# GRU recurrence feeding a routed eight-expert gated feed-forward layer with residual

A Trainium2 kernel in raw Bass, and a series of changes to it. Each change is traced through the code, then its result is given.

The fp32 operands of the large matmuls are scaled by powers of two and split into an fp16 high half and an fp16 remainder, and these matmuls sum three half products (`PROD`). The tensor engine runs `recur(t)` for 256 steps and fills the time between steps with input-gate matmuls (34 per step while `t < TB`) and later with feed-forward matmuls (28 per step). The vector and scalar engines run the gate arithmetic, write the state halves to two alternating `hst` buffers, and `keep` copies them into `hb`, one buffer per block of 32 steps. Input-gate sums of later blocks go through `gi_d` in DRAM by way of four `ev` buffers. Explicit semaphores with counted increments order all engines and transfers, and one byte arena `arena` holds all SBUF buffers.

## The inputs

The reference program's inputs, by name, type and shape:

~~~text
x: float32 [8, 256, 512]
cond_2048: float32 [8, 512]
L0_cond_W_ih: float32 [512, 1536]
L0_cond_W_hh: float32 [512, 1536]
L0_cond_b_ih: float32 [1536]
L0_cond_b_hh: float32 [1536]
L0_ffn_w_gate: float32 [512, 8]
L0_ffn_w_gate_up: float32 [8, 512, 512]
L0_ffn_w_down: float32 [8, 256, 512]
L0_ffn_w_sh_gate_up: float32 [512, 2048]
L0_ffn_w_sh_down: float32 [1024, 512]
~~~

## The kernel

This version passes the check below. Parts that the changes do not touch are left out, as marked.

~~~python
from contextlib import ExitStack
import numpy as np
import concourse.bass as bass
from concourse import mybir
ALU = mybir.AluOpType
ACT = mybir.ActivationFunctionType
AX = mybir.AxisListType
F32 = mybir.dt.float32
F16 = mybir.dt.float16
U32 = mybir.dt.uint32
U8 = mybir.dt.uint8
P = 128
B, T, D = 8, 256, 512
KC = 4
E = 8
TB = 32
NBLK = T // TB
N = TB * B
SUB = 16
CH = 2048
SHIFT = 2
A_SH = 2.0 ** -64
A_RT = 2.0 ** -74
CB = 1024.0
ARENA = 212832
PROD = ((0, 0), (0, 1), (1, 0))
GI_QUOTA = 34
FFN_QUOTA = 28
EARLY = 9
NEV = 4
UNITS = [(n, n + 16 if n < 8 else n - 8) for n in range(24)]
def ffn_order():
    out, mm = [], 0
    for n, i in UNITS:
        if n == 1:
            mm += 24
            out.append(("logits", n, mm))
        if n == 7:
            mm += 2
            out.append(("ct", n, mm))
        mm += 24
        out.append(("gu", n, mm))
        if n >= 8 and n % 2 == 0:
            mm += 1
            out.append(("cb", n, mm))
        if n >= 2:
            mm += 12
            out.append(("down", n - 2, mm))
    for n in (22, 23):
        mm += 12
        out.append(("down", n, mm))
    return out, mm
ORDER, BLOCK_MM = ffn_order()
LAG = 8
def adaln_ffn(nc, x, h0, wih, whh, bih, bhh, wr, wgu, wd, ident, iota, y):
    with ExitStack() as ctx:
        arena = ctx.enter_context(nc.sbuf_tensor("arena", [P, ARENA], U8))
        gi_d = nc.dram_tensor("gi_scratch", [NBLK, P, 12, N], F32)
        def psum(name):
            return ctx.enter_context(nc.psum_tensor(name, [P, 512], F32))
        def sem(name):
            return ctx.enter_context(nc.semaphore(name))
        def sems(name, n):
            return [sem(f"{name}{k}") for k in range(n)]
        def view(off, n, dt):
            size = 2 if dt == F16 else 4
            return arena[:, off:off + n * size].bitcast(dt)
        def need(e, s, v):
            if v > 0:
                e.wait_ge(s, v)
# ... lines 71 to 74 left out
        W_HH, W_GU, W_D, W_IH = 0, 12, 60, 72
        X_MAX = W_GU + SHIFT + 16
        D_MAX = W_GU + SHIFT + 32
        U0 = 87 * CH
        def raw(slot, n):
            return view(slot * CH, n * 512, F32)
        def half(slot, part):
            return view(slot * CH + part * 1024, 512, F16)
        gi_2 = view(U0 + 8192, 3072, F32).rearrange("p (s f n) -> p s f n", s=2, f=12)
        hb = [view(U0 + 4096 * k, 2048, F16).rearrange("p (s c n) -> p s c n", s=2, c=KC) for k in range(2)]
        gi = [view(U0 + 8192 + 6144 * k, 1536, F32).rearrange("p (f n) -> p f n", f=12) for k in range(2)]
        xy = view(U0 + 20480, 1024, F32).rearrange("p (c n) -> p c n", c=KC)
        xp_raw = U0 + 20480
        XS = [U0 + 4096, U0 + 24576]
        ev = [view(o, 256, F32) for o in (71 * CH, 71 * CH + 1024, 86 * CH, 86 * CH + 1024)]
        X = [view(o, 256, F32) for o in (U0 + 24576, U0 + 25600, 86 * CH)]
        AH = [view(o, 512, F16).rearrange("p (s n) -> p s n", s=2) for o in (U0 + 26624, U0 + 27648, 86 * CH + 1024)]
        g0 = U0 + 28672
        Tt = view(g0, 576, F32).rearrange("p (f m) -> p f m", f=12)
        g0 += 2304
        Hs, zh, qq, zc = [view(g0 + 128 * k, 32, F32) for k in range(4)]
        h0f = qq
        g0 += 512
        Uv = view(g0, 96, F32)
        g0 += 384
        c0 = g0
        idf = view(c0, 128, F32)
        cT = view(c0, 256, F16)
        idh = view(c0 + 512, 128, F16)
        sc = view(c0 + 768, 32, F32)
        iot = view(c0 + 896, 8, F32)
        bi = view(c0 + 928, 12, F32)
        bh = view(c0 + 976, 12, F32)
        bs = view(c0 + 1024, 12, F32)
        wr_h = view(c0 + 1072, 64, F16).rearrange("p (s n) -> p s n", s=2)
        hst = [view(c0 + 1200 + 384 * k, 192, F16).rearrange("p (c q n) -> p c q n", q=6, c=KC) for k in range(2)]
        mx = view(c0 + 1968, 48, F32)
        gcol = view(c0 + 2160, 16, F32)
        rt = view(c0 + 2224, 128, F32)
        wr_raw = rt[:, 0:32]
        cmb = view(c0 + 1968, 32, F16).rearrange("p (t s e) -> p t s e", t=2, s=2)
        idx = view(c0 + 2032, 16, U32)
        sel = view(c0 + 2736, 8, F16)
        assert c0 + 2752 <= ARENA
        def x_raw(k):
            return view(xp_raw + CH * k, 512, F32)
        def x_half(p, k, part):
            return view(XS[p % 2] + CH * k + 1024 * part, 512, F16)
        def of_block(a, b):
            return a[:, 1024 * b:1024 * (b + 1)].rearrange("p (c n) -> p c n", c=KC)
        def c3(a):
            return a.rearrange("p (c b) -> p c b", b=B)
        def col(k):
            return sc[:, k:k + 1]
        Tin = Tt.rearrange("p f (i m) -> p f m i", i=3)
        U3 = c3(Uv)
        Ur, Uz, Un = Uv[:, 0:32], Uv[:, 32:64], Uv[:, 64:96]
        whv = [[view((W_HH + c * 3) * CH, 3 * 1024, F16)
                .rearrange("p (g s c k) -> p g s c k", g=3, s=2, c=KC)[:, :, part] for part in range(2)]
               for c in range(KC)]
        (PX0, PIH, PHH, PR, PH, PX1, PX, PGU, PD) = range(9)
        SX0, SIH, SHH, SR, SH_, SX1, SX, SGU, SD = range(10, 19)
        (C_SH, C_TR, C_TN, C_GI0, C_GI1, C_GI, C_IR, C_MIR, C_TG, C_OUT, C_T0, C_T1) = range(20, 32)
        C_NH = 9
        ld_id, ld_small = sem("ld_id"), sem("ld_small")
        ld_ih, ld_hh, ld_xrest, ld_dmax = sems("ld_ih", 2), sems("ld_hh", 2), sems("ld_xrest", 2), sems("ld_dmax", 2)
        ld_xp = sem("ld_xp")
        ld_gu, ld_early, ld_late = sems("ld_gu", 6), sems("ld_early", 2), sems("ld_late", 3)
        ld_gi, ld_xy, st_y = sems("ld_gi", 2), sem("ld_xy"), sem("st_y")
        st_gi = sems("st_gi", NEV)
        ih_sum, hh_sum, x_sum, d_sum, gu_max = sem("ih_sum"), sem("hh_sum"), sem("x_sum"), sem("d_sum"), sem("gu_max")
        spread_cols, spread_in, spread_max, spread_out, scaled = (
            sem("spread_cols"), sem("spread_in"), sem("spread_max"), sem("spread_out"), sem("scaled"))
        v_chain = sem("v_chain")
        ih_hi, ih_lo, hh_hi, hh_lo, x_hi, x_lo = (sem(s) for s in ("ih_hi", "ih_lo", "hh_hi", "hh_lo", "x_hi", "x_lo"))
        gu_hi, gu_lo, d_hi, d_lo = (sem(s) for s in ("gu_hi", "gu_lo", "d_hi", "d_lo"))
        gi_mm, gi_ev_a, gi_ev_v, bias_ready, h_start, router_w = (
            sem(s) for s in ("gi_mm", "gi_ev_a", "gi_ev_v", "bias_ready", "h_start", "router_w"))
        step_mm, tr_r, tr_zn, red_r, red_zn, g_q, g_w, g_zc, g_zh, g_m, g_H, g_hi, g_lo = (
            sem(s) for s in ("step_mm", "tr_r", "tr_zn", "red_r", "red_zn", "g_q", "g_w", "g_zc", "g_zh", "g_m",
# ... lines 155 to 160 left out
        def gi_piece_of(s):
            return (s * SUB * B) // N
        def gi_step(n):
            return (12 * (n - 12) + 12 + LAG) // GI_QUOTA
        def ffn_events(t):
            lo, hi = FFN_QUOTA * (t - TB), FFN_QUOTA * (t - TB + 1)
            if t >= T:
                lo, hi = FFN_QUOTA * (T - TB), 10 ** 6
            return [(b, kind, n) for b in range(NBLK) for kind, n, mm in ORDER if lo <= BLOCK_MM * b + mm + LAG < hi]
        X_STEP = {p: max(0, (144 * (p - 1)) // GI_QUOTA - 3) for p in range(2, NBLK)}
        ROUTER_STAGES = 3
        block = ctx.enter_context(nc.Block())
        @block.sync
        def _(e):
            def load(out, in_, s):
                e.dma_start(out, in_).then_inc(s, 16)
            def piece(w, dst, first, n, s):
                load(raw(dst, n), w[:, 512 * first:512 * (first + n)], s)
            def load_x(p):
                need(e, x_lo, 2 * p)
                load(view(xp_raw, 1024, F32), x[:, 1024 * p:1024 * (p + 1)], ld_xp)
# ... lines 182 to 190 left out
            for q in range(2):
                piece(x, X_MAX + 6 * q, 4 + 6 * q, 6, ld_xrest[q])
            for q in range(2):
                piece(wd, D_MAX + 8 * q, EARLY + 8 * q, (8, 7)[q], ld_dmax[q])
            for q in range(2):
                piece(wgu, W_GU + SHIFT + 8 * q, 8 * q, 8, ld_gu[q])
            e.wait_ge(hh_sum, 1)
            for q in range(2):
                piece(wd, W_D + SHIFT + 5 * q, 5 * q, (5, 4)[q], ld_early[q])
            e.wait_ge(x_sum, 6)
            for q in range(2, 4):
                piece(wgu, W_GU + SHIFT + 8 * q, 8 * q, 8, ld_gu[q])
            load_x(2)
            def load_gi(s):
                off, p = (s * SUB * B) % N, gi_piece_of(s)
                for k in range(NEV):
                    e.wait_ge(st_gi[k], 16 * 3 * p)
                e.wait_ge(g_w, SUB * (s - 1))
                load(gi[s % 2], gi_d[p, :, :, off:off + SUB * B], ld_gi[s % 2])
            for n in range(12, 12 * NBLK):
                if n % 12 == 0 and 2 < n // 12 + 1 < NBLK:
                    load_x(n // 12 + 1)
                e.wait_ge(gi_ev_a, n - 5)
                e.dma_start(gi_d[n // 12, :, n % 12, :], ev[n % NEV]).then_inc(st_gi[n % NEV], 16)
                if n == 38:
                    e.wait_ge(d_sum, 8)
                    for q in range(4, 6):
                        piece(wgu, W_GU + SHIFT + 8 * q, 8 * q, 8, ld_gu[q])
                if n == 72:
                    load_gi(2)
# ... lines 221 to 247 left out
        def _(e):
            def spread_cross(r, k0, nk):
                e.wait_ge(spread_cols, r)
                need(e, ld_id, 16)
                e.matmul(psM[0:nk, 0:128], gcol[:, k0:k0 + nk], idf[:, :], start=True, stop=True).then_inc(spread_in, 1)
            def spread_back(r, nk):
                e.wait_ge(spread_max, r)
                e.matmul(psM[:, 0:nk], mx[0:nk, 40:41].broadcast_to([nk, 128]), idf[0:nk, 0:nk],
                         start=True, stop=True).then_inc(spread_out, 1)
# ... lines 257 to 276 left out
            def all_gates():
                for n in range(12, 12 * NBLK):
                    yield from gates_of(n)
            def logits(b):
                hh = hb[b % 2]
                e.wait_ge(kept, TB * (b + 1))
                e.wait_ge(router_w, 1)
                e.wait_ge(scaled, 4)
                need(e, f_cb, 16 * b)
                for tc in range(2):
                    for c in range(KC):
                        for i, (ph, pw) in enumerate(PROD):
                            r = e.matmul(psM[:, tc * 8:tc * 8 + 8], hh[:, 1 - ph, c, tc * 128:tc * 128 + 128],
                                         wr_h[:, pw, c * 8:c * 8 + 8],
                                         start=(c == 0 and i == 0), stop=(c == KC - 1 and i == 2))
                            if tc == 1 and c == KC - 1 and i == 2:
                                r.then_inc(logit_mm, 1)
                            yield
            def combine_t(b):
                e.wait_ge(combine, b + 1)
                for tc in range(2):
                    r = e.matmul(psM[0:16, 128 * tc:128 * tc + 128], cmb[:, tc].rearrange("p s e -> p (s e)"), idh,
                                 start=True, stop=True)
                    if tc == 1:
                        r.then_inc(ct_mm, 1)
                    yield
            def combine_b(b, ex):
                e.wait_ge(ct_kept, b + 1)
                need(e, f_cb, 16 * b + 2 * ex)
                e.matmul(psM[:, 0:N], sel[0:16, ex:ex + 1].broadcast_to([16, 128]), cT[0:16, 0:N],
                         start=True, stop=True).then_inc(cb_mm, 1)
                yield
            def gate_and_up(b, n, i):
# ... lines 310 to 316 left out
                e.wait_ge(kept, TB * (b + 1))
                need(e, f_up2, u - 1)
                if b == 0 and n < 2:
                    e.wait_ge(gi_ev_a, 12 * NBLK - 6)
                for gu, (ex, o) in enumerate(cols):
                    if b == 0:
                        e.wait_ge(gu_lo, 4 * ex + 4)
                    for c in range(KC):
                        for j, (ph, pw) in enumerate(PROD):
                            r = e.matmul(psU[u % 2][:, 256 * gu:256 * gu + N], half(W_GU + ex * 4 + c, pw)[:, o:o + 128],
                                         hh[:, 1 - ph, c, 0:N], start=(c == 0 and j == 0), stop=(c == KC - 1 and j == 2))
                            if gu == 1 and c == KC - 1 and j == 2:
                                r.then_inc(gate_up, 1)
                            yield
            def down(b, n, i):
                u, d = 24 * b + n, (i - 16) % 24
                e.wait_ge(f_lo, u + 1)
                if b == 0:
                    e.wait_ge(d_lo, d + 1)
                for hc in range(4):
                    if n == 0:
                        need(e, f_out, 4 * (b - 1) + hc + 1)
                    for j, (pa, pw) in enumerate(PROD):
                        r = e.matmul(psD[hc][:, 0:N], half(W_D + d, pw)[:, hc * 128:hc * 128 + 128], AH[u % 3][:, pa, 0:N],
                                     start=(n == 0 and j == 0), stop=(n == 23 and j == 2))
                        if hc == 3 and j == 2:
                            r.then_inc(down_mm, 1)
                        yield
            def all_ffn():
                for b in range(NBLK):
                    for kind, n, _ in ORDER:
                        i = UNITS[n][1]
                        if kind == "logits":
                            yield from logits(b)
                        elif kind == "gu":
                            yield from gate_and_up(b, n, i)
                        elif kind == "ct":
                            yield from combine_t(b)
                        elif kind == "cb":
                            yield from combine_b(b, i // 2)
                        else:
                            yield from down(b, n, i)
            def recur(t):
                prev = hst[(t + 1) % 2]
                if t == 0:
                    e.wait_ge(hh_lo, 12)
                    e.wait_ge(h_start, 1)
                else:
                    e.wait_ge(g_hi, t)
                for c in range(KC):
                    for j in range(4):
                        e.matmul(psG[32 * j:32 * j + 32, 0:384], prev[:, c, 2:6].rearrange("p q n -> p (q n)"),
                                 whv[c][1][:, :, :, 32 * j:32 * j + 32], start=(c == 0), stop=False,
                                 tile_position=(0, 32 * j))
                need(e, g_lo, t)
                for c in range(KC):
                    for j in range(4):
                        r = e.matmul(psG[32 * j:32 * j + 32, 0:384], prev[:, c, 0:4].rearrange("p q n -> p (q n)"),
                                     whv[c][0][:, :, :, 32 * j:32 * j + 32], start=False,
                                     stop=(c == KC - 1), tile_position=(0, 32 * j))
                r.then_inc(step_mm, 1)
            spread_cross(1, PX0, 2)
            spread_back(1, 2)
            for n in range(4):
                for _ in gates_of(n):
                    pass
            spread_cross(2, PHH, 4)
            spread_back(2, 4)
            for n in range(4, 12):
                for _ in gates_of(n):
                    pass
            gates, ffn = all_gates(), all_ffn()
            for t in range(T):
                recur(t)
                if t == 2:
                    spread_cross(3, PX, 1)
                if t == 3:
                    spread_back(3, 1)
                if t == 16:
                    spread_cross(4, PGU, 2)
                if t == 17:
                    spread_back(4, 2)
                if t < TB:
                    for _ in range(GI_QUOTA):
                        next(gates, None)
                else:
                    for _ in range(FFN_QUOTA):
                        next(ffn, None)
            for _ in ffn:
                pass
        @block.vector
        def _(e):
            chain = [0]
            def link(ins):
                ins.then_inc(v_chain, 1)
                chain[0] += 1
            def linked():
                need(e, v_chain, chain[0])
            def rowmax(out, in_):
                return e.tensor_reduce(out, in_, AX.X, ALU.max, apply_absolute_value=True)
            def floors(k0, nk):
                bits = sc[:, k0:k0 + nk].bitcast(U32)
                linked()
                link(e.tensor_scalar(bits, bits, 0x7F800000, None, ALU.bitwise_and))
                linked()
                link(e.reciprocal(sc[:, 10 + k0:10 + k0 + nk], sc[:, k0:k0 + nk]))
                linked()
                return e.tensor_scalar(sc[:, 10 + k0:10 + k0 + nk], sc[:, 10 + k0:10 + k0 + nk], 2.0 ** 14, None, ALU.mult)
            def spread_rows(r, nk):
                e.wait_ge(spread_in, r)
                e.tensor_reduce(mx[0:nk, 40:41], psM[0:nk, 0:128], AX.X, ALU.max).then_inc(spread_max, 1)
            def spread_scale(r, k0, nk):
                e.wait_ge(spread_out, r)
                link(e.tensor_scalar(sc[:, k0:k0 + nk], psM[:, 0:nk], 2.0 ** -40, None, ALU.max))
            def prod(out, a, b, k):
                linked()
                link(e.scalar_tensor_tensor(out=col(out), in0=col(a), scalar=k, in1=col(b), op0=ALU.mult, op1=ALU.mult))
            def low(src, hi, lo, scale, done_hi, v, done):
                e.wait_ge(done_hi, v)
                e.scalar_tensor_tensor(out=lo, in0=src, scalar=scale, in1=hi, op0=ALU.mult,
                                       op1=ALU.subtract).then_inc(done, 1)
            def low_ih(k):
                low(raw(W_IH + SHIFT + k, 1), half(W_IH + k, 0), half(W_IH + k, 1), col(SIH), ih_hi, k + 1, ih_lo)
            def low_hh(k):
                low(raw(W_HH + SHIFT + k, 1), half(W_HH + k, 0), half(W_HH + k, 1), col(SHH), hh_hi, k + 1, hh_lo)
            def low_x(p, k):
                low(x_raw(k), x_half(p, k, 0), x_half(p, k, 1), col((SX0, SX1, SX)[min(p, 2)]), x_hi, 2 * p + k + 1, x_lo)
            def gates_out(n):
                e.wait_ge(gi_mm, n + 1)
                e.wait_ge(bias_ready, 1)
                e.tensor_scalar(gi_2[:, :, n], gi_ps[n % 6][:, 0:N].rearrange("p (s n) -> p s n", s=2), col(C_GI0),
                                bs[:, n:n + 1], ALU.mult, ALU.add).then_inc(gi_ev_v, 1)
            for k in range(2):
                link(e.memset(hst[k], 0.0))
# ... lines 451 to 457 left out
            e.wait_ge(ih_sum, 1)
            rowmax(gcol[:, PIH:PIH + 1], mx[:, 41:44]).then_inc(spread_cols, 1)
            spread_rows(1, 2)
            spread_scale(1, PX0, 2)
# ... lines 462 to 477 left out
            e.wait_ge(ld_xp, 32)
            rowmax(gcol[:, PX1:PX1 + 1], view(xp_raw, 1024, F32)).then_inc(spread_cols, 1)
            spread_rows(2, 4)
            spread_scale(2, PHH, 4)
            linked()
            link(e.tensor_scalar(col(PH), col(PH), 1.0, None, ALU.max))
            floors(PHH, 4).then_inc(scaled, 1)
            e.wait_ge(scaled, 2)
            prod(C_SH, SHH, SH_, 1.0)
            prod(C_TN, PHH, PH, 2.0 ** -28)
            link(e.tensor_tensor(bs[:, 0:8], bi[:, 0:8], bh[:, 0:8], ALU.add))
            link(e.tensor_copy(bs[:, 8:12], bi[:, 8:12]))
            linked()
            link(e.tensor_scalar(bs, bs, col(C_SH), None, ALU.mult))
            linked()
            e.scalar_tensor_tensor(out=col(C_GI0), in0=col(C_T0), scalar=1.0, in1=col(C_SH),
                                   op0=ALU.mult, op1=ALU.mult).then_inc(bias_ready, 1)
            link(e.tensor_scalar(hst[1][:, :, 2], c3(h0f), col(SH_), None, ALU.mult))
            link(e.tensor_scalar(Hs, h0f, col(SH_), None, ALU.mult))
            linked()
            e.tensor_tensor(hst[1][:, :, 0], c3(Hs), hst[1][:, :, 2], ALU.subtract).then_inc(h_start, 1)
            link(e.tensor_scalar(bh, bh, col(C_SH), None, ALU.mult))
            link(e.tensor_scalar(col(C_NH), col(SH_), -0.5, None, ALU.mult))
            link(e.tensor_scalar(col(C_TR), col(C_TN), 0.5, None, ALU.mult))
            linked()
            e.tensor_copy(Tt[:, 8:12, 32:40], bh[:, 8:12].rearrange("p (c o) -> p c o", o=1)
                          .broadcast_to([P, KC, B])).then_inc(h_start, 1)
            for k in range(8, 12):
                low_ih(k)
# ... lines 507 to 513 left out
            e.scalar_tensor_tensor(out=col(C_GI1), in0=col(C_T0), scalar=1.0, in1=col(C_SH),
                                   op0=ALU.mult, op1=ALU.mult).then_inc(bias_ready, 1)
            prod(C_IR, PR, PH, 2.0 ** -28)
            prod(C_MIR, PR, PH, -(2.0 ** -28))
# ... lines 518 to 522 left out
            e.scalar_tensor_tensor(out=wr_h[:, 1], in0=wr_raw, scalar=col(SR), in1=wr_h[:, 0], op0=ALU.mult,
                                   op1=ALU.subtract).then_inc(router_w, 1)
            for k in range(2):
                low_x(1, k)
            def step(t):
                gt = gi[t // SUB % 2][:, :, (t % SUB) * B:(t % SUB) * B + B]
                new = hst[t % 2]
                e.wait_ge(step_mm, t + 1)
                if t == 0:
                    e.wait_ge(h_start, 2)
                e.transpose(Tt[:, 0:4, 0:32], psG[:, 0:128].rearrange("p (f m) -> p f m", m=32)).then_inc(tr_r, 1)
                e.wait_ge(placed, t + 1)
                e.transpose(Tt[:, 4:12, 0:32], psG[:, 128:384].rearrange("p (f m) -> p f m", m=32)).then_inc(tr_zn, 1)
                e.wait_ge(tr_r, t + 1)
                e.tensor_reduce(U3[:, 0:4], Tin[:, 0:4, 0:B], AX.X, ALU.add).then_inc(red_r, 1)
                e.wait_ge(tr_zn, t + 1)
                e.tensor_reduce(U3[:, 4:12], Tin[:, 4:12, 0:B], AX.X, ALU.add).then_inc(red_zn, 1)
                e.wait_ge(th_r, t + 1)
                e.wait_ge(red_zn, t + 1)
                e.scalar_tensor_tensor(out=qq, in0=Ur, scalar=1.0, in1=Un, op0=ALU.add, op1=ALU.mult).then_inc(g_q, 1)
                e.wait_ge(g_q, t + 1)
                e.scalar_tensor_tensor(out=c3(qq), in0=c3(qq), scalar=0.5, in1=gt[:, 8:12, :],
                                       op0=ALU.mult, op1=ALU.add).then_inc(g_w, 1)
                e.wait_ge(th_z, t + 1)
                e.tensor_scalar(zc, Uz, -1.0, col(C_NH), ALU.add, ALU.mult).then_inc(g_zc, 1)
                need(e, g_H, t)
                e.scalar_tensor_tensor(out=zh, in0=Uz, scalar=1.0, in1=Hs, op0=ALU.add, op1=ALU.mult).then_inc(g_zh, 1)
                e.wait_ge(th_n, t + 1)
                e.wait_ge(g_zc, t + 1)
                e.tensor_tensor(zc, zc, qq, ALU.mult).then_inc(g_m, 1)
                e.wait_ge(g_m, t + 1)
                e.wait_ge(g_zh, t + 1)
                e.scalar_tensor_tensor(out=Hs, in0=zh, scalar=0.5, in1=zc, op0=ALU.mult, op1=ALU.add).then_inc(g_H, 1)
                need(e, kept, t - 1)
                e.scalar_tensor_tensor(out=new[:, :, 2], in0=c3(zh), scalar=0.5, in1=c3(zc),
                                       op0=ALU.mult, op1=ALU.add).then_inc(g_hi, 1)
                e.wait_ge(g_H, t + 1)
                e.wait_ge(g_hi, t + 1)
                e.tensor_tensor(new[:, :, 0], c3(Hs), new[:, :, 2], ALU.subtract).then_inc(g_lo, 1)
            def maxima(k):
                e.wait_ge(ld_gu[k // 4], 16)
                rowmax(mx[:, k:k + 1], raw(W_GU + SHIFT + 2 * k, 2)).then_inc(gu_max, 1)
            def low_gu(k):
                low(raw(W_GU + SHIFT + k, 1), half(W_GU + k, 0), half(W_GU + k, 1), col(SGU), gu_hi, k + 1, gu_lo)
            def low_d(k):
                low(raw(W_D + SHIFT + k, 1), half(W_D + k, 0), half(W_D + k, 1), col(SD), d_hi, k + 1, d_lo)
            def setup(t):
                if t in X_STEP.values():
                    p = next(p for p in X_STEP if X_STEP[p] == t)
                    if t > 3:
                        for k in range(2):
                            low_x(p, k)
                if t == 1:
                    e.wait_ge(x_sum, 6)
                    rowmax(gcol[:, PX:PX + 1], gcol[:, 10:16]).then_inc(spread_cols, 1)
                if t == 3:
                    spread_rows(3, 1)
                    spread_scale(3, PX, 1)
                    floors(PX, 1).then_inc(scaled, 1)
                    e.wait_ge(scaled, 3)
                    prod(C_T0, PX, PIH, 2.0 ** -28)
                    linked()
                    e.scalar_tensor_tensor(out=col(C_GI), in0=col(C_T0), scalar=1.0, in1=col(C_SH),
                                           op0=ALU.mult, op1=ALU.mult).then_inc(bias_ready, 1)
                    for p in X_STEP:
                        if X_STEP[p] <= 3:
                            for k in range(2):
                                low_x(p, k)
                if t < 16:
                    for k in range(24 * t // 16, 24 * (t + 1) // 16):
                        maxima(k)
                if t == 16:
                    e.wait_ge(gu_max, 24)
                    e.wait_ge(d_sum, 13)
                    link(rowmax(gcol[:, PGU:PGU + 1], mx[:, 0:24]))
                    linked()
                    rowmax(gcol[:, PD:PD + 1], mx[:, 24:37]).then_inc(spread_cols, 1)
                if t == 17:
                    spread_rows(4, 2)
                    spread_scale(4, PGU, 2)
                    floors(PGU, 2).then_inc(scaled, 1)
                    e.wait_ge(scaled, 4)
                    prod(C_TG, PGU, PH, 2.0 ** -29)
                    prod(C_T0, PGU, PH, 2.0 ** 3)
                    prod(C_T1, C_T0, C_T0, 1.0)
                    prod(C_OUT, PD, C_T1, 2.0 ** -13)
                    linked()
                if 18 <= t < TB:
                    for k in range(48 * (t - 18) // 14, 48 * (t - 17) // 14):
                        low_gu(k)
                if TB <= t < TB + 24:
                    low_d(t - TB)
            TC = (slice(0, 8), slice(8, 16))
            m8, pr, p8, t1, t2 = (rt[:, 16 * k:16 * k + 16] for k in range(5))
            fi, w2, sm = rt[:, 80:96], rt[:, 96:112], rt[:, 112:128]
            def pair(a):
                return a.rearrange("p (t e) -> p t e", e=E)
            r_count = [0]
            def rlink(ins):
                ins.then_inc(r_chain, 1)
                r_count[0] += 1
            def rlinked():
                need(e, r_chain, r_count[0])
            def router(b, stage):
# ... lines 627 to 648 left out
                else:
# ... lines 650 to 664 left out
                    rlinked()
                    e.tensor_tensor(cmb[:, :, 1], pair(w2), cmb[:, :, 0], ALU.subtract).then_inc(combine, 1)
            def unit_low(u):
                x_, a_ = X[u % 3], AH[u % 3]
                e.wait_ge(f_hi, u + 1)
                e.tensor_tensor(a_[:, 1], x_, a_[:, 0], ALU.subtract).then_inc(f_lo, 1)
            waiting = []
            def unit_up(b, n):
# ... lines 673 to 675 left out
                e.scalar_tensor_tensor(out=x_, in0=x_, scalar=1.0, in1=ps[:, 0:N], op0=ALU.add,
                                       op1=ALU.mult).then_inc(f_up1, 1)
                if waiting:
                    unit_low(waiting.pop())
                e.wait_ge(f_up1, u + 1)
                e.scalar_tensor_tensor(out=x_, in0=x_, scalar=A_RT if i < 16 else A_SH, in1=ps[:, 256:256 + N],
                                       op0=ALU.mult, op1=ALU.mult).then_inc(f_up2, 1)
                if i < 16:
                    e.wait_ge(f_up2, u + 1)
                    e.wait_ge(cb_mm, 8 * b + i // 2 + 1)
                    e.tensor_tensor(x_, x_, psM[:, 0:N], ALU.mult).then_inc(f_cb, 1)
                waiting.append(u)
            def finish(b, hc):
                e.wait_ge(down_mm, 24 * b + 24)
                e.wait_ge(ld_xy, 16 * (b + 1))
                e.scalar_tensor_tensor(out=xy[:, hc], in0=psD[hc][:, 0:N], scalar=col(C_OUT), in1=xy[:, hc],
                                       op0=ALU.mult, op1=ALU.add).then_inc(f_out, 1)
            for t in range(T + 1):
                if t < T:
# ... lines 695 to 709 left out
        def _(e):
            def high(hi, src, scale, done):
                e.activation(hi, src, ACT.Copy, scale=scale).then_inc(done, 1)
            def high_ih(k):
                e.wait_ge(ld_ih[k // 6], 16)
                need(e, ih_lo, k - SHIFT + 1)
                high(half(W_IH + k, 0), raw(W_IH + SHIFT + k, 1), col(SIH), ih_hi)
            def high_hh(k):
                e.wait_ge(ld_hh[k // 6], 16)
                need(e, hh_lo, k - SHIFT + 1)
                high(half(W_HH + k, 0), raw(W_HH + SHIFT + k, 1), col(SHH), hh_hi)
            def high_x(p, k):
                e.wait_ge(ld_xp, 16 * (p + 1))
                if p == 2:
                    e.wait_ge(scaled, 3)
                need(e, gi_mm, 12 * (p - 1))
                high(x_half(p, k, 0), x_raw(k), col((SX0, SX1, SX)[min(p, 2)]), x_hi)
            def gates_out(n):
                p = n // 12
                cg = col((C_GI0, C_GI1, C_GI)[min(p, 2)])
                ps = gi_ps[n % 6][:, 0:N]
                e.wait_ge(gi_mm, n + 1)
                e.wait_ge(bias_ready, min(p, 2) + 1)
                if p == 0:
                    e.activation(gi_2[:, :, n], ps.rearrange("p (s n) -> p s n", s=2), ACT.Identity, bias=bs[:, n:n + 1],
                                 scale=cg).then_inc(gi_ev_a, 1)
                else:
                    need(e, st_gi[n % NEV], 16 * ((n - 12) // NEV))
                    e.activation(ev[n % NEV], ps, ACT.Identity, bias=bs[:, n % 12:n % 12 + 1], scale=cg).then_inc(gi_ev_a, 1)
            def sum_x(k):
                e.wait_ge(ld_xrest[k // 3], 16)
                e.activation(raw(X_MAX + 2 * k, 2), raw(X_MAX + 2 * k, 2), ACT.Abs,
                             accum_out=gcol[:, 10 + k:11 + k]).then_inc(x_sum, 1)
            junk = raw(W_GU, 2)
            def sum_d(k):
# ... lines 745 to 755 left out
                need(e, d_sum, k)
                e.activation(junk[:, 0:of.shape[-1]], of, ACT.Abs, accum_out=mx[:, 24 + k:25 + k]).then_inc(d_sum, 1)
            e.wait_ge(ld_ih[1], 16)
            e.activation(raw(W_D + 1, 3), raw(W_IH + SHIFT + 9, 3), ACT.Abs, accum_out=mx[:, 42:43]).then_inc(ih_sum, 1)
            e.wait_ge(scaled, 1)
            for k in range(2):
# ... lines 762 to 766 left out
            e.wait_ge(ih_sum, 1)
            e.activation(raw(W_D + 1, 9), raw(W_HH + SHIFT + 3, 9), ACT.Abs, accum_out=mx[:, 45:46]).then_inc(hh_sum, 1)
            for k in range(3):
                sum_x(k)
# ... lines 771 to 777 left out
            def place(t):
                s = t // SUB
                gt = gi[s % 2][:, :, (t % SUB) * B:(t % SUB) * B + B]
                if s < 2:
                    e.wait_ge(gi_ev_a, 6)
                    e.wait_ge(gi_ev_v, 6)
                else:
                    e.wait_ge(ld_gi[s % 2], 16 * (s // 2))
                need(e, red_zn, t)
                e.activation(Tt[:, 0:8, 32:40], gt[:, 0:8], ACT.Copy).then_inc(placed, 1)
            place(0)
            for k in range(2):
                high_x(1, k)
            for k in range(3, 6):
                sum_x(k)
            def step(t):
                e.wait_ge(red_r, t + 1)
                e.activation(Ur, Ur, ACT.Tanh, scale=col(C_TR)).then_inc(th_r, 1)
                e.wait_ge(red_zn, t + 1)
                e.activation(Uz, Uz, ACT.Tanh, scale=col(C_TR)).then_inc(th_z, 1)
                e.wait_ge(g_w, t + 1)
                e.activation(qq, qq, ACT.Tanh, scale=col(C_TN)).then_inc(th_n, 1)
                if t + 1 < T:
                    place(t + 1)
            def keep(t):
                b = t // TB
                tl = (t % TB) * B
                if tl == 0 and b == 1:
                    e.wait_ge(gi_mm, 12 * (NBLK - 1))
                if tl == 0 and b >= 2:
                    e.wait_ge(gate_up, 24 * (b - 1))
                e.wait_ge(g_lo, t + 1)
                e.activation(hb[b % 2][:, :, :, tl:tl + B].rearrange("p s c n -> p c s n"),
                             hst[t % 2][:, :, 0:3:2],
                             ACT.Copy).then_inc(kept, 1)
            def high_gu(k):
                e.wait_ge(ld_gu[k // 8], 16)
                if k == 0:
                    e.wait_ge(scaled, 4)
                need(e, gu_lo, k - SHIFT + 1)
                high(half(W_GU + k, 0), raw(W_GU + SHIFT + k, 1), col(SGU), gu_hi)
            def high_d(k):
                if k < EARLY:
                    e.wait_ge(ld_early[k // 5], 16)
                else:
                    e.wait_ge(ld_late[(k - EARLY) // 5], 16)
                need(e, d_lo, k - SHIFT + 1)
                if k == 0:
                    e.wait_ge(gu_lo, 48)
                high(half(W_D + k, 0), raw(W_D + SHIFT + k, 1), col(SD), d_hi)
            def setup(t):
                if t > 3 and t in X_STEP.values():
                    p = next(p for p in X_STEP if X_STEP[p] == t)
                    for k in range(2):
                        high_x(p, k)
                if t == 3:
                    for p in X_STEP:
                        if X_STEP[p] <= 3:
                            for k in range(2):
                                high_x(p, k)
                if t < 13:
                    sum_d(t)
                if 18 <= t < TB:
                    for k in range(48 * (t - 18) // 14, 48 * (t - 17) // 14):
                        high_gu(k)
                if TB <= t < TB + 24:
                    high_d(t - TB)
            def unit_gate(b, n):
                u = 24 * b + n
                e.wait_ge(gate_up, u + 1)
                need(e, f_lo, u - 2)
                if u == 0:
                    e.wait_ge(gi_mm, 12 * NBLK)
                    for k in range(NEV):
                        e.wait_ge(st_gi[k], 16 * 3 * (NBLK - 1))
                e.activation(X[u % 3], psU[u % 2][:, 0:N], ACT.Tanh, scale=col(C_TG)).then_inc(f_gate, 1)
            def unit_high(b, n):
                u, i = 24 * b + n, UNITS[n][1]
                if i < 16:
                    e.wait_ge(f_cb, 16 * b + i + 1)
                else:
                    e.wait_ge(f_up2, u + 1)
                need(e, down_mm, u - 2)
                e.activation(AH[u % 3][:, 0], X[u % 3], ACT.Copy).then_inc(f_hi, 1)
            def router(b):
                m8, pr, sm = rt[:, 0:16], rt[:, 16:32], rt[:, 112:128]
                lg = psM[:, 0:16]
                e.wait_ge(r_chain, 21 * b + 3)
                for k, o in enumerate((slice(0, 8), slice(8, 16))):
                    e.activation(pr[:, o], lg[:, o], ACT.Exp, bias=sm[:, k:k + 1], scale=col(C_IR),
                                 accum_out=sm[:, 2 + k:3 + k]).then_inc(r_exp, 1)
            def keep_ct(b):
                e.wait_ge(ct_mm, b + 1)
                e.activation(cT[0:16, 0:N], psM[0:16, 0:N], ACT.Copy).then_inc(ct_kept, 1)
            gates_next = 12
            for t in range(T + 1):
# ... lines 874 to 888 left out
def kernel(x, cond_2048, L0_cond_W_ih, L0_cond_W_hh, L0_cond_b_ih, L0_cond_b_hh, L0_ffn_w_gate,
# ... lines 890 to 893 left out
    def rows(w):
        k, m = w.shape
        return np.asarray(w).reshape(k // 128, 128, m).transpose(1, 0, 2)
# ... lines 897 to 913 left out
    args = [nc.dram_tensor(n, a.shape, mybir.dt.from_np(a.dtype), kind="ExternalInput").ap()
            for n, a in arrays.items()]
    out = nc.dram_tensor("y", (128, 8192), F32, kind="ExternalOutput").ap()
# ... lines 917 to 921 left out
~~~

## The check

Each version is built for the chip and then run in the instruction-level simulator with its race detector on. The run must end, and the outputs must be finite and agree with the reference within bounds. A version can fail by a data race (a PSUM bank conflict among them), a semaphore race, a deadlock, NaN or inf, wrong values, a read of memory that it has not written, or a refusal by the build. The simulator fills memory that was never written with NaN and refuses most reads of bytes that still belong to an earlier tile.

## Change 1, to the kernel above

~~~diff
--- before.py
+++ after.py
@@ -324,7 +324,7 @@
                     for c in range(KC):
                         for j, (ph, pw) in enumerate(PROD):
                             r = e.matmul(psU[u % 2][:, 256 * gu:256 * gu + N], half(W_GU + ex * 4 + c, pw)[:, o:o + 128],
-                                         hh[:, 1 - ph, c, 0:N], start=(c == 0 and j == 0), stop=(c == KC - 1 and j == 2))
+                                         hh[:, ph, c, 0:N], start=(c == 0 and j == 0), stop=(c == KC - 1 and j == 2))
                             if gu == 1 and c == KC - 1 and j == 2:
                                 r.then_inc(gate_up, 1)
                             yield
~~~

The change makes the matmuls in `gate_and_up` index the halves of `hh` by `ph` instead of `1 - ph`, while `logits` keeps `1 - ph`. Two things are to be checked: whether the three products of `PROD`, with the planes in the order `keep` writes them, give the gate and up sums within the bounds, and whether `hh` is fully written under `kept` when either plane is read.

`keep` copies `hst[t % 2][:, :, 0:3:2]`, so plane 0 of `hb` is the remainder and plane 1 the high half. Indexed by `ph`, `PROD` gives remainder × high weight, remainder × low weight and high × high weight. The one term missing is high × low weight. `low_gu` forms that low weight as the scaled source minus its fp16 rounding, at most 2^-11 of the weight. Each gate and up sum is off by at most about 5e-4 of its terms, which is lower precision inside the bounds. `logits` keeps `1 - ph`, so the expert choice sees the same sums. The `start` and `stop` flags depend on `c` and `j` alone.

`gate_and_up` waits for `kept` at `TB * (b + 1)`. Each `keep` is one activation that writes both planes for 8 columns, and 32 of them cover 256, which is `N`. Both planes are full at the wait. Before a buffer is written again, `keep` waits for `gate_up` at `24 * (b - 1)`, all units of its former block.

Verdict: it passes the check.

Result: the version passed the check.

## Change 2, on top of change 1

~~~diff
--- before.py
+++ after.py
@@ -92,9 +92,9 @@
         g0 = U0 + 28672
         Tt = view(g0, 576, F32).rearrange("p (f m) -> p f m", f=12)
         g0 += 2304
-        Hs, zh, qq, zc = [view(g0 + 128 * k, 32, F32) for k in range(4)]
+        Hs, zh, qq, zc, nc1 = [view(g0 + 128 * k, 32, F32) for k in range(5)]
         h0f = qq
-        g0 += 512
+        g0 += 640
         Uv = view(g0, 96, F32)
         g0 += 384
         c0 = g0
@@ -107,15 +107,15 @@
         bh = view(c0 + 976, 12, F32)
         bs = view(c0 + 1024, 12, F32)
         wr_h = view(c0 + 1072, 64, F16).rearrange("p (s n) -> p s n", s=2)
-        hst = [view(c0 + 1200 + 384 * k, 192, F16).rearrange("p (c q n) -> p c q n", q=6, c=KC) for k in range(2)]
-        mx = view(c0 + 1968, 48, F32)
-        gcol = view(c0 + 2160, 16, F32)
-        rt = view(c0 + 2224, 128, F32)
+        hst = [view(c0 + 1200 + 256 * k, 128, F16).rearrange("p (c q n) -> p c q n", q=4, c=KC) for k in range(2)]
+        mx = view(c0 + 1712, 48, F32)
+        gcol = view(c0 + 1904, 16, F32)
+        rt = view(c0 + 1968, 128, F32)
         wr_raw = rt[:, 0:32]
-        cmb = view(c0 + 1968, 32, F16).rearrange("p (t s e) -> p t s e", t=2, s=2)
-        idx = view(c0 + 2032, 16, U32)
-        sel = view(c0 + 2736, 8, F16)
-        assert c0 + 2752 <= ARENA
+        cmb = view(c0 + 2480, 32, F16).rearrange("p (t s e) -> p t s e", t=2, s=2)
+        idx = view(c0 + 2544, 16, U32)
+        sel = view(c0 + 2608, 8, F16)
+        assert c0 + 2624 <= ARENA
         def x_raw(k):
             return view(xp_raw + CH * k, 512, F32)
         def x_half(p, k, part):
@@ -362,18 +362,13 @@
                     e.wait_ge(hh_lo, 12)
                     e.wait_ge(h_start, 1)
                 else:
-                    e.wait_ge(g_hi, t)
+                    e.wait_ge(g_lo, t)
                 for c in range(KC):
-                    for j in range(4):
-                        e.matmul(psG[32 * j:32 * j + 32, 0:384], prev[:, c, 2:6].rearrange("p q n -> p (q n)"),
-                                 whv[c][1][:, :, :, 32 * j:32 * j + 32], start=(c == 0), stop=False,
-                                 tile_position=(0, 32 * j))
-                need(e, g_lo, t)
-                for c in range(KC):
-                    for j in range(4):
-                        r = e.matmul(psG[32 * j:32 * j + 32, 0:384], prev[:, c, 0:4].rearrange("p q n -> p (q n)"),
-                                     whv[c][0][:, :, :, 32 * j:32 * j + 32], start=False,
-                                     stop=(c == KC - 1), tile_position=(0, 32 * j))
+                    for part in range(2):
+                        for j in range(4):
+                            r = e.matmul(psG[32 * j:32 * j + 32, 0:384], prev[:, c].rearrange("p q n -> p (q n)"),
+                                         whv[c][part][:, :, :, 32 * j:32 * j + 32], start=(c == 0 and part == 0),
+                                         stop=(c == KC - 1 and part == 1), tile_position=(0, 32 * j))
                 r.then_inc(step_mm, 1)
             spread_cross(1, PX0, 2)
             spread_back(1, 2)
@@ -492,12 +487,13 @@
             linked()
             e.scalar_tensor_tensor(out=col(C_GI0), in0=col(C_T0), scalar=1.0, in1=col(C_SH),
                                    op0=ALU.mult, op1=ALU.mult).then_inc(bias_ready, 1)
-            link(e.tensor_scalar(hst[1][:, :, 2], c3(h0f), col(SH_), None, ALU.mult))
+            link(e.tensor_scalar(hst[1][:, :, 0], c3(h0f), col(SH_), None, ALU.mult))
             link(e.tensor_scalar(Hs, h0f, col(SH_), None, ALU.mult))
+            link(e.memset(nc1, -0.5))
             linked()
-            e.tensor_tensor(hst[1][:, :, 0], c3(Hs), hst[1][:, :, 2], ALU.subtract).then_inc(h_start, 1)
+            e.tensor_tensor(hst[1][:, :, 2], c3(Hs), hst[1][:, :, 0], ALU.subtract).then_inc(h_start, 1)
             link(e.tensor_scalar(bh, bh, col(C_SH), None, ALU.mult))
-            link(e.tensor_scalar(col(C_NH), col(SH_), -0.5, None, ALU.mult))
+            link(e.tensor_scalar(nc1, nc1, col(SH_), None, ALU.mult))
             link(e.tensor_scalar(col(C_TR), col(C_TN), 0.5, None, ALU.mult))
             linked()
             e.tensor_copy(Tt[:, 8:12, 32:40], bh[:, 8:12].rearrange("p (c o) -> p c o", o=1)
@@ -544,7 +540,7 @@
                 e.scalar_tensor_tensor(out=c3(qq), in0=c3(qq), scalar=0.5, in1=gt[:, 8:12, :],
                                        op0=ALU.mult, op1=ALU.add).then_inc(g_w, 1)
                 e.wait_ge(th_z, t + 1)
-                e.tensor_scalar(zc, Uz, -1.0, col(C_NH), ALU.add, ALU.mult).then_inc(g_zc, 1)
+                e.scalar_tensor_tensor(out=zc, in0=Uz, scalar=-1.0, in1=nc1, op0=ALU.add, op1=ALU.mult).then_inc(g_zc, 1)
                 need(e, g_H, t)
                 e.scalar_tensor_tensor(out=zh, in0=Uz, scalar=1.0, in1=Hs, op0=ALU.add, op1=ALU.mult).then_inc(g_zh, 1)
                 e.wait_ge(th_n, t + 1)
@@ -554,11 +550,11 @@
                 e.wait_ge(g_zh, t + 1)
                 e.scalar_tensor_tensor(out=Hs, in0=zh, scalar=0.5, in1=zc, op0=ALU.mult, op1=ALU.add).then_inc(g_H, 1)
                 need(e, kept, t - 1)
-                e.scalar_tensor_tensor(out=new[:, :, 2], in0=c3(zh), scalar=0.5, in1=c3(zc),
+                e.scalar_tensor_tensor(out=new[:, :, 0], in0=c3(zh), scalar=0.5, in1=c3(zc),
                                        op0=ALU.mult, op1=ALU.add).then_inc(g_hi, 1)
                 e.wait_ge(g_H, t + 1)
                 e.wait_ge(g_hi, t + 1)
-                e.tensor_tensor(new[:, :, 0], c3(Hs), new[:, :, 2], ALU.subtract).then_inc(g_lo, 1)
+                e.tensor_tensor(new[:, :, 2], c3(Hs), new[:, :, 0], ALU.subtract).then_inc(g_lo, 1)
             def maxima(k):
                 e.wait_ge(ld_gu[k // 4], 16)
                 rowmax(mx[:, k:k + 1], raw(W_GU + SHIFT + 2 * k, 2)).then_inc(gu_max, 1)
@@ -808,7 +804,7 @@
                     e.wait_ge(gate_up, 24 * (b - 1))
                 e.wait_ge(g_lo, t + 1)
                 e.activation(hb[b % 2][:, :, :, tl:tl + B].rearrange("p s c n -> p c s n"),
-                             hst[t % 2][:, :, 0:3:2],
+                             hst[t % 2].rearrange("p c (s z) n -> p c s z n", s=2)[:, :, :, 0],
                              ACT.Copy).then_inc(kept, 1)
             def high_gu(k):
                 e.wait_ge(ld_gu[k // 8], 16)
~~~

The change narrows `hst` to four slots with the high half first, multiplies all four by both weight halves in `recur`, replaces `C_NH` by `nc1` and moves several small buffers. Two things are to be checked: whether the moved `mx`, `rt`, `cmb`, `idx` and `sel` overlap no live bytes, and whether the new slot order suits `recur`, `keep`, `logits` and `gate_and_up` within the bounds.

Counted from `c0`, the two `hst` views take 256 bytes each, 1200 to 1712. `mx` runs to 1904, `gcol` to 1968, `rt` to 2480, `cmb` to 2544, `idx` to 2608 and `sel` to 2624. Each starts where the one before ends. `nc1` fills bytes 512 to 640 of its group and `Uv` starts behind it. `c0` is 210176, so the end, 212800, fits `ARENA` of 212832. No live bytes are shared.

Slots 0 and 2 hold high half and remainder, slots 1 and 3 the memset zeros. `recur` multiplies all by both weight halves, and the sum over `Tin` adds the groups: the full product. Its `g_lo` wait covers slot 0 too, since the subtraction waits for `g_hi`.

With `q=4` the split picks slots 0 and 2, so plane 0 is high, as `ph` in `gate_and_up` wants. `logits`, with `1 - ph`, loses only high × the remainder of the router weight, at most 2^-11 of each term, so an expert choice can differ only between logits that lie about that close. `nc1` is filled and scaled under `linked()` before `h_start` reaches 2.

Verdict: it passes the check.

Result: the version passed the check.

## Change 3, on top of change 2

~~~diff
--- before.py
+++ after.py
@@ -135,7 +135,6 @@
         (PX0, PIH, PHH, PR, PH, PX1, PX, PGU, PD) = range(9)
         SX0, SIH, SHH, SR, SH_, SX1, SX, SGU, SD = range(10, 19)
         (C_SH, C_TR, C_TN, C_GI0, C_GI1, C_GI, C_IR, C_MIR, C_TG, C_OUT, C_T0, C_T1) = range(20, 32)
-        C_NH = 9
         ld_id, ld_small = sem("ld_id"), sem("ld_small")
         ld_ih, ld_hh, ld_xrest, ld_dmax = sems("ld_ih", 2), sems("ld_hh", 2), sems("ld_xrest", 2), sems("ld_dmax", 2)
         ld_xp = sem("ld_xp")
@@ -286,7 +285,7 @@
                 for tc in range(2):
                     for c in range(KC):
                         for i, (ph, pw) in enumerate(PROD):
-                            r = e.matmul(psM[:, tc * 8:tc * 8 + 8], hh[:, 1 - ph, c, tc * 128:tc * 128 + 128],
+                            r = e.matmul(psM[:, tc * 8:tc * 8 + 8], hh[:, ph, c, tc * 128:tc * 128 + 128],
                                          wr_h[:, pw, c * 8:c * 8 + 8],
                                          start=(c == 0 and i == 0), stop=(c == KC - 1 and i == 2))
                             if tc == 1 and c == KC - 1 and i == 2:
@@ -554,7 +553,7 @@
                                        op0=ALU.mult, op1=ALU.add).then_inc(g_hi, 1)
                 e.wait_ge(g_H, t + 1)
                 e.wait_ge(g_hi, t + 1)
-                e.tensor_tensor(new[:, :, 2], c3(Hs), new[:, :, 0], ALU.subtract).then_inc(g_lo, 1)
+                e.tensor_tensor(new[:, :, 0], c3(Hs), new[:, :, 2], ALU.subtract).then_inc(g_lo, 1)
             def maxima(k):
                 e.wait_ge(ld_gu[k // 4], 16)
                 rowmax(mx[:, k:k + 1], raw(W_GU + SHIFT + 2 * k, 2)).then_inc(gu_max, 1)
~~~

The change drops the constant `C_NH`, indexes `hh` by `ph` in `logits`, and makes the last subtraction of `step` write slot 0 of `new` from `Hs` and slot 2. Two things are to be checked: whether slots 0 and 2 then hold halves that represent `Hs` accurately enough for `recur` and `keep`, and whether the `hb` planes match the `ph` order in `logits`.

In `step`, the instruction that raises `g_hi` writes slot 0. The subtraction waits for `g_hi` at `t + 1`, then writes slot 0 again as `Hs` minus slot 2. Slot 2 holds the memset zeros in `hst[0]` and the remainder of `h0f` in `hst[1]`. In both buffers slots 0 and 2 add up to `Hs` within one fp16 rounding, 2^-11.

`recur` sums both slots times both weight halves, so its product is off by at most about 5e-4. `Hs` itself is F32 and updated from `zh` and `zc`, so this rounding reaches the carried state only through the gate sums. `recur` waits for `g_lo` at `t` and `keep` for `g_lo` at `t + 1`, both behind the second write. The halves are ordered and accurate enough.

`keep` splits `q=4` into pairs, so slot 0 goes to plane 0 and slot 2 to plane 1. Under `ph`, `logits` forms plane 0 × high weight, plane 0 × low weight and plane 1 × high weight, which suits this order. `C_NH` is free to go: `step` multiplies by `nc1` in its place.

Verdict: it passes the check.

Result: the version passed the check.

## Change 4, on top of change 2

~~~diff
--- before.py
+++ after.py
@@ -35,11 +35,11 @@
         if n == 1:
             mm += 24
             out.append(("logits", n, mm))
-        if n == 7:
+        mm += 24
+        out.append(("gu", n, mm))
+        if n == 8:
             mm += 2
             out.append(("ct", n, mm))
-        mm += 24
-        out.append(("gu", n, mm))
         if n >= 8 and n % 2 == 0:
             mm += 1
             out.append(("cb", n, mm))
@@ -135,7 +135,6 @@
         (PX0, PIH, PHH, PR, PH, PX1, PX, PGU, PD) = range(9)
         SX0, SIH, SHH, SR, SH_, SX1, SX, SGU, SD = range(10, 19)
         (C_SH, C_TR, C_TN, C_GI0, C_GI1, C_GI, C_IR, C_MIR, C_TG, C_OUT, C_T0, C_T1) = range(20, 32)
-        C_NH = 9
         ld_id, ld_small = sem("ld_id"), sem("ld_small")
         ld_ih, ld_hh, ld_xrest, ld_dmax = sems("ld_ih", 2), sems("ld_hh", 2), sems("ld_xrest", 2), sems("ld_dmax", 2)
         ld_xp = sem("ld_xp")
@@ -286,7 +285,7 @@
                 for tc in range(2):
                     for c in range(KC):
                         for i, (ph, pw) in enumerate(PROD):
-                            r = e.matmul(psM[:, tc * 8:tc * 8 + 8], hh[:, 1 - ph, c, tc * 128:tc * 128 + 128],
+                            r = e.matmul(psM[:, tc * 8:tc * 8 + 8], hh[:, ph, c, tc * 128:tc * 128 + 128],
                                          wr_h[:, pw, c * 8:c * 8 + 8],
                                          start=(c == 0 and i == 0), stop=(c == KC - 1 and i == 2))
                             if tc == 1 and c == KC - 1 and i == 2:
@@ -383,9 +382,9 @@
             gates, ffn = all_gates(), all_ffn()
             for t in range(T):
                 recur(t)
-                if t == 2:
+                if t == 6:
                     spread_cross(3, PX, 1)
-                if t == 3:
+                if t == 7:
                     spread_back(3, 1)
                 if t == 16:
                     spread_cross(4, PGU, 2)
@@ -565,13 +564,13 @@
             def setup(t):
                 if t in X_STEP.values():
                     p = next(p for p in X_STEP if X_STEP[p] == t)
-                    if t > 3:
+                    if t > 7:
                         for k in range(2):
                             low_x(p, k)
-                if t == 1:
+                if t == 6:
                     e.wait_ge(x_sum, 6)
                     rowmax(gcol[:, PX:PX + 1], gcol[:, 10:16]).then_inc(spread_cols, 1)
-                if t == 3:
+                if t == 7:
                     spread_rows(3, 1)
                     spread_scale(3, PX, 1)
                     floors(PX, 1).then_inc(scaled, 1)
@@ -581,7 +580,7 @@
                     e.scalar_tensor_tensor(out=col(C_GI), in0=col(C_T0), scalar=1.0, in1=col(C_SH),
                                            op0=ALU.mult, op1=ALU.mult).then_inc(bias_ready, 1)
                     for p in X_STEP:
-                        if X_STEP[p] <= 3:
+                        if X_STEP[p] <= 7:
                             for k in range(2):
                                 low_x(p, k)
                 if t < 16:
@@ -822,13 +821,13 @@
                     e.wait_ge(gu_lo, 48)
                 high(half(W_D + k, 0), raw(W_D + SHIFT + k, 1), col(SD), d_hi)
             def setup(t):
-                if t > 3 and t in X_STEP.values():
+                if t > 7 and t in X_STEP.values():
                     p = next(p for p in X_STEP if X_STEP[p] == t)
                     for k in range(2):
                         high_x(p, k)
-                if t == 3:
+                if t == 7:
                     for p in X_STEP:
-                        if X_STEP[p] <= 3:
+                        if X_STEP[p] <= 7:
                             for k in range(2):
                                 high_x(p, k)
                 if t < 13:
~~~

The change moves `ct` behind the `gu` of unit 8, indexes `hh` by `ph` in `logits`, drops `C_NH`, and moves the third spread and its `x` conversions to steps 6 and 7. Two things are to be checked: whether the gate matmuls queued before step 7 can get the `x_lo` they need, and whether `keep_ct` is reached before any wait that depends on `ct_kept`.

Each trip on the tensor engine runs `recur(t)` and then 34 gate matmuls. A piece of `x` takes 12 × 12 = 144, so trips 0 to 3 issue 136, and trip 4 finishes piece 1 with 8 and goes on to piece 2. Piece 2 reads halves made by `low_x(2, k)`, the fifth and sixth increments of `x_lo`. `X_STEP[2]` is 144 // 34 - 3 = 1, so these calls now stand in the vector engine's `if t == 7:` branch.

In trip 4 the tensor engine waits for `x_lo` 6 with 4 given, ahead of `recur(5)`. The vector engine ends `step(4)` and stops in `step(5)`, where `step_mm` must be 6, which `recur(5)` would supply. `setup(7)` lies beyond, and its `spread_rows(3, 1)` needs the tensor engine's trip 6 as well. The circle is closed.

A second risk concerns `keep_ct`: `unit_high` of unit 8 waits for `f_cb`, hence for `cb_mm` and `ct_kept`, while `ORDER` now puts `gu` 8 before `ct`, so a scalar engine that runs `unit_high` and `keep_ct` in this order would wait for itself. That work starts at trip 32, so trip 4 stalls first.

Verdict: it deadlocks.

Result: the version deadlocked.

~~~text
DeadlockException: Deadlock detected!
simulate(): machine quiescent with 9 timeline(s) still parked — deadlock:
  Core 0: PE waits for DVE, DVE waits for PE.
  Core 0: PE is stuck at I-925 (EventSemaphore, just before kernel.py:270): x_lo (Sem146) is 4 and must be >= 6. DVE I-18741 (TensorScalarPtr, kernel.py:430) would add 1, but comes 60 instructions after I-18634, where DVE is stuck; 11 more instructions would add to it.
  Core 0: DVE is stuck at I-18634 (StreamTranspose, kernel.py:528): step_mm (Sem157) is 5 and must be >= 6. PE I-990 (Matmult, kernel.py:368) would add 1, but comes 60 instructions after I-925, where PE is stuck; 250 more instructions would add to it.
[cut]
~~~

## Change 5, on top of change 2

~~~diff
--- before.py
+++ after.py
@@ -35,11 +35,11 @@
         if n == 1:
             mm += 24
             out.append(("logits", n, mm))
-        if n == 7:
+        mm += 24
+        out.append(("gu", n, mm))
+        if n == 8:
             mm += 2
             out.append(("ct", n, mm))
-        mm += 24
-        out.append(("gu", n, mm))
         if n >= 8 and n % 2 == 0:
             mm += 1
             out.append(("cb", n, mm))
@@ -135,7 +135,6 @@
         (PX0, PIH, PHH, PR, PH, PX1, PX, PGU, PD) = range(9)
         SX0, SIH, SHH, SR, SH_, SX1, SX, SGU, SD = range(10, 19)
         (C_SH, C_TR, C_TN, C_GI0, C_GI1, C_GI, C_IR, C_MIR, C_TG, C_OUT, C_T0, C_T1) = range(20, 32)
-        C_NH = 9
         ld_id, ld_small = sem("ld_id"), sem("ld_small")
         ld_ih, ld_hh, ld_xrest, ld_dmax = sems("ld_ih", 2), sems("ld_hh", 2), sems("ld_xrest", 2), sems("ld_dmax", 2)
         ld_xp = sem("ld_xp")
@@ -201,6 +200,9 @@
             for q in range(2, 4):
                 piece(wgu, W_GU + SHIFT + 8 * q, 8 * q, 8, ld_gu[q])
             load_x(2)
+            e.wait_ge(d_sum, 8)
+            for q in range(4, 6):
+                piece(wgu, W_GU + SHIFT + 8 * q, 8 * q, 8, ld_gu[q])
             def load_gi(s):
                 off, p = (s * SUB * B) % N, gi_piece_of(s)
                 for k in range(NEV):
@@ -286,7 +288,7 @@
                 for tc in range(2):
                     for c in range(KC):
                         for i, (ph, pw) in enumerate(PROD):
-                            r = e.matmul(psM[:, tc * 8:tc * 8 + 8], hh[:, 1 - ph, c, tc * 128:tc * 128 + 128],
+                            r = e.matmul(psM[:, tc * 8:tc * 8 + 8], hh[:, ph, c, tc * 128:tc * 128 + 128],
                                          wr_h[:, pw, c * 8:c * 8 + 8],
                                          start=(c == 0 and i == 0), stop=(c == KC - 1 and i == 2))
                             if tc == 1 and c == KC - 1 and i == 2:
@@ -565,13 +567,13 @@
             def setup(t):
                 if t in X_STEP.values():
                     p = next(p for p in X_STEP if X_STEP[p] == t)
-                    if t > 3:
+                    if t > 7:
                         for k in range(2):
                             low_x(p, k)
-                if t == 1:
+                if t == 6:
                     e.wait_ge(x_sum, 6)
                     rowmax(gcol[:, PX:PX + 1], gcol[:, 10:16]).then_inc(spread_cols, 1)
-                if t == 3:
+                if t == 7:
                     spread_rows(3, 1)
                     spread_scale(3, PX, 1)
                     floors(PX, 1).then_inc(scaled, 1)
@@ -581,7 +583,7 @@
                     e.scalar_tensor_tensor(out=col(C_GI), in0=col(C_T0), scalar=1.0, in1=col(C_SH),
                                            op0=ALU.mult, op1=ALU.mult).then_inc(bias_ready, 1)
                     for p in X_STEP:
-                        if X_STEP[p] <= 3:
+                        if X_STEP[p] <= 7:
                             for k in range(2):
                                 low_x(p, k)
                 if t < 16:
@@ -822,13 +824,13 @@
                     e.wait_ge(gu_lo, 48)
                 high(half(W_D + k, 0), raw(W_D + SHIFT + k, 1), col(SD), d_hi)
             def setup(t):
-                if t > 3 and t in X_STEP.values():
+                if t > 7 and t in X_STEP.values():
                     p = next(p for p in X_STEP if X_STEP[p] == t)
                     for k in range(2):
                         high_x(p, k)
-                if t == 3:
+                if t == 7:
                     for p in X_STEP:
-                        if X_STEP[p] <= 3:
+                        if X_STEP[p] <= 7:
                             for k in range(2):
                                 high_x(p, k)
                 if t < 13:
~~~

The change delays the vector and scalar work of the third spread to steps 6 and 7, adds an earlier load of the last `wgu` pieces, moves `ct` and reindexes `logits`. Two things are to be checked: whether `spread_cross(3, PX, 1)` at `t == 2` can obtain `spread_cols`, and whether sync's added `d_sum` wait and loads are compatible with the `st_gi` stores and `n == 38` loads.

On the tensor engine `spread_cross(3, PX, 1)` still stands at `t == 2`, behind `recur(2)`, and waits for `spread_cols` 3. The vector engine's third increment now stands in `if t == 6:`. Before that, `step(3)` waits for `step_mm` 4, which only `recur(3)` supplies, and `recur(3)` is queued behind the `spread_cross`. These two engines hold each other.

Sync now waits for `d_sum` 8 before its loop over `n` starts, so not one `gi_d` store has been issued. The scalar engine adds to `d_sum` once per `sum_d(t)` in `setup(t)`; the eighth is in `setup(7)`. Its `gates_out(16)` belongs to step `gi_step(16)` = 68 // 34 = 2 and needs `st_gi[0]` at 16. That increment comes from sync's store for `n` = 12, behind the `d_sum` wait. Scalar waits for sync, and sync waits for scalar.

The two circles lie on different engines, and neither releases the other. The repeated `wgu` loads at `n == 38` and the moved `ct` lie beyond both, so neither is reached.

Verdict: it deadlocks.

Result: the version deadlocked.

~~~text
DeadlockException: Deadlock detected!
simulate(): machine quiescent with 10 timeline(s) still parked — deadlock:
  Core 0: ACT waits for SP, SP waits for ACT.
  Core 0: ACT is stuck at I-27993 (Activation, kernel.py:736): st_gi0 (Sem126) is 0 and must be >= 16. SP I-83 (DMACopy, kernel.py:216) would add 16, but comes 2 instructions after I-80, where SP is stuck; 20 more instructions would add to it.
  Core 0: SP is stuck at I-80 (DMACopy, kernel.py:175): d_sum (Sem133) is 2 and must be >= 8. ACT I-28006 (Activation, kernel.py:755) would add 1, but comes 7 instructions after I-27993, where ACT is stuck; 10 more instructions would add to it.
[cut]
~~~

## Change 6, to the kernel above

~~~diff
--- before.py
+++ after.py
@@ -558,7 +558,7 @@
                                        op0=ALU.mult, op1=ALU.add).then_inc(g_hi, 1)
                 e.wait_ge(g_H, t + 1)
                 e.wait_ge(g_hi, t + 1)
-                e.tensor_tensor(new[:, :, 0], c3(Hs), new[:, :, 2], ALU.subtract).then_inc(g_lo, 1)
+                e.tensor_tensor(new[:, :, 2], c3(Hs), new[:, :, 0], ALU.subtract).then_inc(g_lo, 1)
             def maxima(k):
                 e.wait_ge(ld_gu[k // 4], 16)
                 rowmax(mx[:, k:k + 1], raw(W_GU + SHIFT + 2 * k, 2)).then_inc(gu_max, 1)
@@ -808,7 +808,7 @@
                     e.wait_ge(gate_up, 24 * (b - 1))
                 e.wait_ge(g_lo, t + 1)
                 e.activation(hb[b % 2][:, :, :, tl:tl + B].rearrange("p s c n -> p c s n"),
-                             hst[t % 2][:, :, 0:3:2],
+                             hst[t % 2].rearrange("p c (s z) n -> p c s z n", s=2)[:, :, :, 0],
                              ACT.Copy).then_inc(kept, 1)
             def high_gu(k):
                 e.wait_ge(ld_gu[k // 8], 16)
~~~

The change makes the last subtraction of `step` write slot 2 of `new` from `Hs` and slot 0, and makes `keep` select slots through a `(s z)` split. Two things are to be checked: whether the slots that `recur` reads after `g_hi` stay unwritten until those reads end, and whether the split selects the slots of the six-slot `hst` that hold the two halves of `Hs`.

In `step(0)`, `new` is `hst[0]`. The instruction that raises `g_hi` writes `new[:, :, 2]`. The changed subtraction waits for `g_hi` and writes `new[:, :, 2]` a second time, raising `g_lo`. `recur(1)` takes `prev` as `hst[0]`, waits `e.wait_ge(g_hi, t)` with `t` 1, and its first matmuls read `prev[:, c, 2:6]`, slot 2 included. Their `g_lo` wait comes only after these 16 matmuls.

One `g_hi` increment thus releases both the second write on the vector engine and the read on the tensor engine, with nothing between them: a data race. In `hst[0]` slot 0 still holds memset zeros, so this rewrite stores equal values; in `hst[1]` slot 0 holds the remainder of `h0f`, so slot 2 can change under the reader.

At the second place `q=6` gives `z` of 3, so the split picks slots 0 and 3, and plane 1 of `hb` receives zeros. That is a second fault, in values. The feed-forward matmuls that read `hb` start at `t` 32, so the race in `recur(1)` is met first.

Verdict: it fails with a data race.

Result: the version failed with a data race.

~~~text
RaceCondition: Single-core race (core 0)
READ(arena) without proper synchronization with prior op WRITE(arena) which is DVE instruction #90, but this READ is only synchronized with DVE instructions through #89.
Prior Instruction I-18761 : DVE TensorTensor wait:S[g_hi]>=1 out=[dt.float16@arena_set+105640:[[106416, 128], [48, 4], [1, 8]]] in=[dt.float32@arena_set+52288:[[53208, 128], [1, 32]], dt.float16@arena_set+105624:[[106416, 128], [48, 4], [1, 8]]] op=AluOpType.subtract  update:S[g_lo]++1
Current Instruction I-655 :  PE Matmult wait:S[g_hi]>=1 out=[dt.float32@psG_set:[[512, 32], [1, 384]]] in=[dt.float16@arena_set+512:[[106416, 128], [1024, 3], [128, 4], [1, 32]], dt.float16@arena_set+105640:[[106416, 128], [1, 32]]] start_tensor_calc=True stop_tensor_calc=False tile_size=(128, 32) tile_position=(0, 0) 
~~~

## Change 7, to the kernel above

~~~diff
--- before.py
+++ after.py
@@ -558,7 +558,7 @@
                                        op0=ALU.mult, op1=ALU.add).then_inc(g_hi, 1)
                 e.wait_ge(g_H, t + 1)
                 e.wait_ge(g_hi, t + 1)
-                e.tensor_tensor(new[:, :, 0], c3(Hs), new[:, :, 2], ALU.subtract).then_inc(g_lo, 1)
+                e.tensor_tensor(new[:, :, 4], c3(Hs), new[:, :, 0], ALU.subtract).then_inc(g_lo, 1)
             def maxima(k):
                 e.wait_ge(ld_gu[k // 4], 16)
                 rowmax(mx[:, k:k + 1], raw(W_GU + SHIFT + 2 * k, 2)).then_inc(gu_max, 1)
@@ -808,7 +808,7 @@
                     e.wait_ge(gate_up, 24 * (b - 1))
                 e.wait_ge(g_lo, t + 1)
                 e.activation(hb[b % 2][:, :, :, tl:tl + B].rearrange("p s c n -> p c s n"),
-                             hst[t % 2][:, :, 0:3:2],
+                             hst[t % 2][:, :, 0:5:4],
                              ACT.Copy).then_inc(kept, 1)
             def high_gu(k):
                 e.wait_ge(ld_gu[k // 8], 16)
~~~

The change makes the last subtraction of `step` write slot 4 of `new` from `Hs` and slot 0, and makes `keep` copy slots 0 and 4 of `hst`. Two things are to be checked: whether the ranges `2:6` and `0:4` in `recur` still pair each half with the intended weights, and whether the write of slot 4 is ordered against the `recur` matmuls that start at `g_hi`.

`recur` pairs `prev[:, c, 2:6]` with `whv[c][1]`, the low weights, and `prev[:, c, 0:4]` with `whv[c][0]`, the high weights. `Tin` adds the groups of slots 2 and 4 from the first range and of slots 0 and 2 from the second. The changed line puts `Hs` minus slot 0 into slot 4, and in `hst[0]` slot 0 holds memset zeros. High × low weight then enters twice and remainder × high weight is gone. The pairing is broken, though only by about 2^-11 of the product.

For the order, take `step(0)`, which writes `hst[0]`. The write of slot 2 raises `g_hi` to 1; the subtraction waits for that, writes slot 4 and raises `g_lo`. `recur(1)` waits for `g_hi` 1 and at once reads slots 2, 3, 4 and 5 of `hst[0]`, while `need(e, g_lo, t)` stands only behind these matmuls.

The write and the read of slot 4 are both released by the same `g_hi` increment on two engines, so they race. This comes at `recur(1)`, before any output could show the smaller fault.

Verdict: it fails with a data race.

Result: the version failed with a data race.

~~~text
RaceCondition: Single-core race (core 0)
READ(arena) without proper synchronization with prior op WRITE(arena) which is DVE instruction #90, but this READ is only synchronized with DVE instructions through #89.
Prior Instruction I-18761 : DVE TensorTensor wait:S[g_hi]>=1 out=[dt.float16@arena_set+105656:[[106416, 128], [48, 4], [1, 8]]] in=[dt.float32@arena_set+52288:[[53208, 128], [1, 32]], dt.float16@arena_set+105624:[[106416, 128], [48, 4], [1, 8]]] op=AluOpType.subtract  update:S[g_lo]++1
Current Instruction I-655 :  PE Matmult wait:S[g_hi]>=1 out=[dt.float32@psG_set:[[512, 32], [1, 384]]] in=[dt.float16@arena_set+512:[[106416, 128], [1024, 3], [128, 4], [1, 32]], dt.float16@arena_set+105640:[[106416, 128], [1, 32]]] start_tensor_calc=True stop_tensor_calc=False tile_size=(128, 32) tile_position=(0, 0) 
~~~
